# DLRM tower: five transpose groups per tile, and a last round with its own PSUM places and a reordered tail across TensorE, VectorE and ScalarE

A Trainium2 kernel in raw Bass, reviewed for correctness before it was run.

## The reference

~~~python
import numpy as np
import jax
import jax.numpy as jnp
def _softmax(x, axis=-1):
    return jax.nn.softmax(x, axis=axis)
def _gelu(x):
    return jax.nn.gelu(x, approximate=True)
def _silu(x):
    return jax.nn.silu(x)
def _sigmoid(x):
    return jax.nn.sigmoid(x)
def _layernorm(x, axis=-1, eps=1e-05):
    m = jnp.mean(x, axis=axis, keepdims=True)
    v = jnp.var(x, axis=axis, keepdims=True)
    return (x - m) / jnp.sqrt(v + eps)
def _scatter_add(tgt, idx, src, axis=0):
    return tgt.at[idx].add(src)
def _segment_sum(src, seg, n):
    return jax.ops.segment_sum(src, seg, n)
kernel_name = 'mk_dlrm_tower_d1_rec_r8_e07e4a'
def setup_inputs(seed: int=0):
    np.random.seed(seed)
    _w = jnp.asarray
    def _rec_inputs():
        import jax
        import jax.numpy as jnp
        _tk = jax.random.key(seed)
        dense_ctx = jax.random.normal(jax.random.fold_in(_tk, 190), (512, 16), jnp.float32)
        ids = jnp.stack([jax.random.randint(jax.random.fold_in(_tk, 200 + f), (512,), 0, v, jnp.int32) for f, v in enumerate([1250, 12500, 1250, 1250, 1000, 1000, 1000, 12500, 12500, 125000, 1000, 1250, 12500, 12500, 1000, 1250, 12500, 1250, 1000, 1250, 12500, 12500, 1000, 1000, 1000, 1250, 1250])], axis=1)
        tbl_0 = 0.05 * jax.random.normal(jax.random.fold_in(_tk, 500 + 0), (1250, 128), jnp.float32)
        tbl_1 = 0.05 * jax.random.normal(jax.random.fold_in(_tk, 500 + 1), (12500, 128), jnp.float32)
        tbl_2 = 0.05 * jax.random.normal(jax.random.fold_in(_tk, 500 + 2), (1250, 128), jnp.float32)
        tbl_3 = 0.05 * jax.random.normal(jax.random.fold_in(_tk, 500 + 3), (1250, 128), jnp.float32)
        tbl_4 = 0.05 * jax.random.normal(jax.random.fold_in(_tk, 500 + 4), (1000, 128), jnp.float32)
        tbl_5 = 0.05 * jax.random.normal(jax.random.fold_in(_tk, 500 + 5), (1000, 128), jnp.float32)
        tbl_6 = 0.05 * jax.random.normal(jax.random.fold_in(_tk, 500 + 6), (1000, 128), jnp.float32)
        tbl_7 = 0.05 * jax.random.normal(jax.random.fold_in(_tk, 500 + 7), (12500, 128), jnp.float32)
        tbl_8 = 0.05 * jax.random.normal(jax.random.fold_in(_tk, 500 + 8), (12500, 128), jnp.float32)
        tbl_9 = 0.05 * jax.random.normal(jax.random.fold_in(_tk, 500 + 9), (125000, 128), jnp.float32)
        tbl_10 = 0.05 * jax.random.normal(jax.random.fold_in(_tk, 500 + 10), (1000, 128), jnp.float32)
        tbl_11 = 0.05 * jax.random.normal(jax.random.fold_in(_tk, 500 + 11), (1250, 128), jnp.float32)
        tbl_12 = 0.05 * jax.random.normal(jax.random.fold_in(_tk, 500 + 12), (12500, 128), jnp.float32)
        tbl_13 = 0.05 * jax.random.normal(jax.random.fold_in(_tk, 500 + 13), (12500, 128), jnp.float32)
        tbl_14 = 0.05 * jax.random.normal(jax.random.fold_in(_tk, 500 + 14), (1000, 128), jnp.float32)
        tbl_15 = 0.05 * jax.random.normal(jax.random.fold_in(_tk, 500 + 15), (1250, 128), jnp.float32)
        tbl_16 = 0.05 * jax.random.normal(jax.random.fold_in(_tk, 500 + 16), (12500, 128), jnp.float32)
        tbl_17 = 0.05 * jax.random.normal(jax.random.fold_in(_tk, 500 + 17), (1250, 128), jnp.float32)
        tbl_18 = 0.05 * jax.random.normal(jax.random.fold_in(_tk, 500 + 18), (1000, 128), jnp.float32)
        tbl_19 = 0.05 * jax.random.normal(jax.random.fold_in(_tk, 500 + 19), (1250, 128), jnp.float32)
        tbl_20 = 0.05 * jax.random.normal(jax.random.fold_in(_tk, 500 + 20), (12500, 128), jnp.float32)
        tbl_21 = 0.05 * jax.random.normal(jax.random.fold_in(_tk, 500 + 21), (12500, 128), jnp.float32)
        tbl_22 = 0.05 * jax.random.normal(jax.random.fold_in(_tk, 500 + 22), (1000, 128), jnp.float32)
        tbl_23 = 0.05 * jax.random.normal(jax.random.fold_in(_tk, 500 + 23), (1000, 128), jnp.float32)
        tbl_24 = 0.05 * jax.random.normal(jax.random.fold_in(_tk, 500 + 24), (1000, 128), jnp.float32)
        tbl_25 = 0.05 * jax.random.normal(jax.random.fold_in(_tk, 500 + 25), (1250, 128), jnp.float32)
        tbl_26 = 0.05 * jax.random.normal(jax.random.fold_in(_tk, 500 + 26), (1250, 128), jnp.float32)
        _rk = jax.random.fold_in(_tk, 7)
        W_top1 = 0.0521996 * jax.random.normal(jax.random.fold_in(_tk, 801), (367, 512), jnp.float32)
        W_top2 = 0.0441942 * jax.random.normal(jax.random.fold_in(_tk, 802), (512, 256), jnp.float32)
        W_top3 = 0.0625 * jax.random.normal(jax.random.fold_in(_tk, 803), (256, 1), jnp.float32)
        b_top1 = jnp.zeros((512,), jnp.float32)
        b_top2 = jnp.zeros((256,), jnp.float32)
        return (dense_ctx, ids, tbl_0, tbl_1, tbl_2, tbl_3, tbl_4, tbl_5, tbl_6, tbl_7, tbl_8, tbl_9, tbl_10, tbl_11, tbl_12, tbl_13, tbl_14, tbl_15, tbl_16, tbl_17, tbl_18, tbl_19, tbl_20, tbl_21, tbl_22, tbl_23, tbl_24, tbl_25, tbl_26, W_top1, b_top1, W_top2, b_top2, W_top3)
    dense_ctx, ids, tbl_0, tbl_1, tbl_2, tbl_3, tbl_4, tbl_5, tbl_6, tbl_7, tbl_8, tbl_9, tbl_10, tbl_11, tbl_12, tbl_13, tbl_14, tbl_15, tbl_16, tbl_17, tbl_18, tbl_19, tbl_20, tbl_21, tbl_22, tbl_23, tbl_24, tbl_25, tbl_26, W_top1, b_top1, W_top2, b_top2, W_top3 = _rec_inputs()
    def _L0_rec_setup():
        import jax, jax.numpy as jnp
        import numpy as np
        key = jax.random.key(seed)
        B, F, D = (2048, 27, 128)
        inputs = jax.random.normal(key, (B, F, D), dtype=jnp.float32)
        return {'inputs': inputs, 'num_feas': F}
    _L0_rec_all = _L0_rec_setup()
    _L0_rec_in = {k: v for k, v in _L0_rec_all.items() if k in ()}
    del _L0_rec_all
    return {'dense_ctx': dense_ctx, 'ids': ids, 'tbl_0': tbl_0, 'tbl_1': tbl_1, 'tbl_2': tbl_2, 'tbl_3': tbl_3, 'tbl_4': tbl_4, 'tbl_5': tbl_5, 'tbl_6': tbl_6, 'tbl_7': tbl_7, 'tbl_8': tbl_8, 'tbl_9': tbl_9, 'tbl_10': tbl_10, 'tbl_11': tbl_11, 'tbl_12': tbl_12, 'tbl_13': tbl_13, 'tbl_14': tbl_14, 'tbl_15': tbl_15, 'tbl_16': tbl_16, 'tbl_17': tbl_17, 'tbl_18': tbl_18, 'tbl_19': tbl_19, 'tbl_20': tbl_20, 'tbl_21': tbl_21, 'tbl_22': tbl_22, 'tbl_23': tbl_23, 'tbl_24': tbl_24, 'tbl_25': tbl_25, 'tbl_26': tbl_26, 'W_top1': W_top1, 'b_top1': b_top1, 'W_top2': W_top2, 'b_top2': b_top2, 'W_top3': W_top3}
def reference(dense_ctx, ids, tbl_0, tbl_1, tbl_2, tbl_3, tbl_4, tbl_5, tbl_6, tbl_7, tbl_8, tbl_9, tbl_10, tbl_11, tbl_12, tbl_13, tbl_14, tbl_15, tbl_16, tbl_17, tbl_18, tbl_19, tbl_20, tbl_21, tbl_22, tbl_23, tbl_24, tbl_25, tbl_26, W_top1, b_top1, W_top2, b_top2, W_top3):
    import jax
    import jax.numpy as jnp
    def _L0_rec_ref(inputs, num_feas):
        import jax, jax.numpy as jnp
        import numpy as np
        dot_products = jnp.einsum('bnd,bmd->bnm', inputs, inputs)
        r, c = np.tril_indices(num_feas, k=-1)
        flat_interactions = dot_products[:, c, r]
        return flat_interactions
    e = jnp.stack([tbl_0[ids[:, 0]], tbl_1[ids[:, 1]], tbl_2[ids[:, 2]], tbl_3[ids[:, 3]], tbl_4[ids[:, 4]], tbl_5[ids[:, 5]], tbl_6[ids[:, 6]], tbl_7[ids[:, 7]], tbl_8[ids[:, 8]], tbl_9[ids[:, 9]], tbl_10[ids[:, 10]], tbl_11[ids[:, 11]], tbl_12[ids[:, 12]], tbl_13[ids[:, 13]], tbl_14[ids[:, 14]], tbl_15[ids[:, 15]], tbl_16[ids[:, 16]], tbl_17[ids[:, 17]], tbl_18[ids[:, 18]], tbl_19[ids[:, 19]], tbl_20[ids[:, 20]], tbl_21[ids[:, 21]], tbl_22[ids[:, 22]], tbl_23[ids[:, 23]], tbl_24[ids[:, 24]], tbl_25[ids[:, 25]], tbl_26[ids[:, 26]]], axis=1)
    z = _L0_rec_ref(e, 27)
    z = z.reshape(z.shape[0], -1)
    h = jnp.concatenate([z, dense_ctx], axis=1)
    h = jnp.maximum(h @ W_top1 + b_top1, 0.0)
    h = jnp.maximum(h @ W_top2 + b_top2, 0.0)
    y = h @ W_top3
    return y
_drawn_inputs = setup_inputs
def setup_inputs(seed=0):
    import zlib
    import numpy as np
    out = dict(_drawn_inputs(seed))
    spreads = {'b_top1': (0.0, 0.1), 'b_top2': (0.0, 0.1)}
    factors = {}
    for name, (base, spread) in spreads.items():
        noise = np.random.default_rng([zlib.crc32(name.encode()), seed]).standard_normal(out[name].shape)
        drawn = base * np.exp(spread * noise) if base else spread * noise
        out[name] = jnp.asarray(drawn.astype(out[name].dtype))
    for name, factor in factors.items():
        out[name] = (out[name] * factor).astype(out[name].dtype)
    return out
~~~

## The kernel before

This version passed the check below.

~~~python
import numpy as np
import concourse.bass as bass
from concourse import mybir
from contextlib import ExitStack
B = 512
F = 27
D = 128
ND = 16
H1, H2 = 512, 256
P = 128
T = B // P
SLOT = 32
GS = P // SLOT
GROUPS = P // GS
UNIT = 8
UNITS = GROUPS // UNIT
GM = (GS - 1) * SLOT + F
US = UNIT * GS
Q = P // SLOT
BANK = 512
HALF = (F - 1) // 2
MERGED = HALF + 1
K1 = -(-MERGED // Q)
DENSE_Q, DENSE_K = Q - 1, MERGED - K1 * (Q - 1)
ROWS_OH = 1000
CH = 8
CR = ROWS_OH // CH
ONEHOT = [4, 5, 6, 10, 14, 18, 22, 23, 24]
X = len(ONEHOT)
NT = 3
GATHERED = [f for f in range(F) if f not in ONEHOT]
NG = len(GATHERED)
ORDER = ONEHOT + GATHERED
TRANS = 4
TG = [(a, min(a + TRANS, NG - 1)) for a in range(0, NG - 1, TRANS)] + [(NG - 1, NG)]
NTG = len(TG)
MC = H1 // P
MC2 = H2 // P
WARM = 11
BETWEEN = [0, 2, 1, 1, 2, 1, 1, 1, 3]
EARLY_TR = sum(BETWEEN)
assert len(BETWEEN) == X
def fill_order():
    groups = [("tr", t, g) for t in range(T) for g in range(NTG)]
    order = []
    for n in range(X):
        order.append(("oh", n))
        order += groups[:BETWEEN[n]]
        groups = groups[BETWEEN[n]:]
    return order + groups
def tower(nc, ids, ids_t, dense_t, tbls, w1, w2, cols, pick, y):
    fp32, f32r, bf16, i32, u16 = (mybir.dt.float32, mybir.dt.float32r, mybir.dt.bfloat16, mybir.dt.int32,
                                  mybir.dt.uint16)
    ALU = mybir.AluOpType
    ACT = mybir.ActivationFunctionType
    FILLS = fill_order()
    FILL_NO = {w: i for i, w in enumerate(FILLS)}
    EARLY = FILLS[:X + EARLY_TR]
    def bank(i):
        return i % 4 if i < len(EARLY) else i % 2
    def before(i):
        return next((j for j in range(i - 1, -1, -1) if bank(j) == bank(i)), None)
    def taker(i):
        return "act" if i < len(EARLY) or i % 2 else "dve"
    def taken_of(i):
        return sum(taker(j) == taker(i) for j in range(i + 1))
    with ExitStack() as ctx:
        def sb(name, shape, dt=fp32):
            return ctx.enter_context(nc.sbuf_tensor(name, shape, dt))
        def pb(name, shape):
            return ctx.enter_context(nc.psum_tensor(name, shape, fp32))
        def sem(name):
            return ctx.enter_context(nc.semaphore(name))
        ids_sb = sb("ids_sb", [P, T, F], i32)
        ids_bc = sb("ids_bc", [CR, NT, B], i32)
        table = sb("table", [CR, NT, CH * D])
        high = sb("high", [CR, 2, CH * D], f32r)
        low = sb("low", [CR, 2, CH * D], f32r)
        onehot = sb("onehot", [CR, 2, CH, B], f32r)
        row_int = sb("row_int", [P, CH], i32)
        row_no = sb("row_no", [P, CH])
        emb = sb("emb", [P, T, NG, D])
        embT = sb("embT", [P, T, P, SLOT])
        ident = sb("ident", [P, P], bf16)
        dots = sb("dots", [P, T, 2, K1, P])
        pick_sb = sb("pick_sb", [P, K1], i32)
        w1_sb = sb("w1_sb", [P, K1, H1])
        w2_sb = sb("w2_sb", [P, MC, H2])
        cols_sb = sb("cols_sb", [P, MC + 2 * MC2])
        b1_sb = cols_sb[:, 0:MC]
        b2_sb = cols_sb[:, MC:MC + MC2]
        w3_sb = cols_sb[:, MC + MC2:MC + 2 * MC2]
        h1 = sb("h1", [P, MC, 2 * P])
        h2 = sb("h2", [P, MC2, 2 * P])
        y_sb = sb("y_sb", [1, B])
        fill = pb("fill", [P, 4, BANK])
        gram = [pb(f"gram{i}", [P, UNIT, P]) for i in range(2)]
        layer = [fill[:, 2 + i, :] for i in range(2)]
        emb_h = emb[:].bitcast(bf16).rearrange("p t n (d h) -> p t n h d", h=2)
        fill_h = fill[:].bitcast(bf16).rearrange("p i (n h b) -> p i n h b", h=2, b=P)
        fill_u = fill[:].bitcast(u16).rearrange("p i (n h b) -> p i b n h", h=2, b=P)
        embT_u = embT[:].bitcast(u16).rearrange("p t b (s h) -> p t b s h", h=2)
        ids_in = sem("ids_in")
        idsbc_in = [sem(f"idsbc_in{n}") for n in range(X)]
        table_in = [sem(f"table_in{n}") for n in range(X)]
        w1_in = sem("w1_in")
        rest_in = sem("rest_in")
        dense_in = sem("dense_in")
        gathered = [[sem(f"gathered{t}_{g}") for g in range(NTG)] for t in range(T)]
        row_made = sem("row_made")
        row_ready = sem("row_ready")
        ident_zero = sem("ident_zero")
        ident_ready = sem("ident_ready")
        zeros_ready = sem("zeros_ready")
        gram_zero = sem("gram_zero")
        dots_zero = sem("dots_zero")
        onehot_ready = sem("onehot_ready")
        high_ready = sem("high_ready")
        low_ready = sem("low_ready")
        filled = sem("filled")
        taken_v = sem("taken_v")
        taken_a = sem("taken_a")
        gram_ready = sem("gram_ready")
        dots_a = sem("dots_a")
        dots_v = sem("dots_v")
        merged = sem("merged")
        layer1_ready = sem("layer1_ready")
        h1_a = sem("h1_a")
        h1_v = sem("h1_v")
        layer2_ready = sem("layer2_ready")
        h2_a = sem("h2_a")
        h2_v = sem("h2_v")
        layer3_ready = sem("layer3_ready")
        y_ready = sem("y_ready")
        y_out = sem("y_out")
        block = ctx.enter_context(nc.Block())
        @block.sync
        def _(sp):
            sp.dma_start(ids_sb[:], ids.rearrange("(t p) f -> p t f", p=P)).then_inc(ids_in, 16)
            for n, f in enumerate(ONEHOT):
                if n == NT:
                    sp.dma_start(w1_sb[:], w1).then_inc(w1_in, 16)
                if n >= NT:
                    sp.wait_ge(filled, FILL_NO[("oh", n - NT)] + 1)
                sp.dma_start(ids_bc[:, n % NT, :], ids_t[f:f + 1, :].broadcast_to([CR, B])).then_inc(idsbc_in[n], 16)
                sp.dma_start(table[:, n % NT, :], tbls[f].rearrange("(p c) d -> p (c d)", c=CH)).then_inc(
                    table_in[n], 16)
            sp.dma_start(w2_sb[:], w2.rearrange("(c p) n -> p c n", p=P)).then_inc(rest_in, 16)
            sp.dma_start(cols_sb[:], cols).then_inc(rest_in, 16)
            sp.dma_start(pick_sb[:], pick).then_inc(rest_in, 16)
            sp.wait_ge(dots_zero, 1)
            sp.dma_start(dots[DENSE_Q * SLOT:DENSE_Q * SLOT + ND, :, 0, DENSE_K, :],
                         dense_t.rearrange("n (t b) -> n t b", t=T)).then_inc(dense_in, 16)
            sp.wait_ge(y_ready, 3)
            sp.dma_start(y, y_sb[:, :]).then_inc(y_out, 16)
            sp.wait_ge(y_out, 16)
        @block.gpsimd
        def _(pool):
            nc.gpsimd.iota(row_int[:], pattern=[[1, CH]], base=0, channel_multiplier=CH).then_inc(row_made, 1)
            nc.gpsimd.memset(ident[:], 0.0).then_inc(ident_zero, 1)
            pool.wait_ge(ident_zero, 1)
            nc.gpsimd.affine_select(out=ident[:], in_=ident[:], compare_op=ALU.not_equal, fill=1.0, base=0,
                                    pattern=[[-1, P]], channel_multiplier=1).then_inc(ident_ready, 1)
            pool.wait_ge(ids_in, 16)
            for t in range(T):
                for g, (a, e) in enumerate(TG):
                    for n in range(a, e):
                        f = GATHERED[n]
                        nc.gpsimd.indirect_dma_start(
                            out=emb[:, t, n, :], out_offset=None, in_=tbls[f],
                            in_offset=bass.IndirectOffsetOnAxis(ap=ids_sb[:, t, f:f + 1], axis=0),
                        ).then_inc(gathered[t][g], 16)
        def take_fill(eng, copy, taken, what):
            i = FILL_NO[what]
            eng.wait_ge(filled, i + 1)
            if what[0] == "oh":
                copy(embT[:, :, :, what[1]].rearrange("p t b -> p (t b)"), fill[:, bank(i), :]).then_inc(taken, 1)
            else:
                _, t, g = what
                a, e = TG[g]
                copy(embT_u[:, t, :, X + a:X + e, :], fill_u[:, bank(i), :, 0:e - a, :]).then_inc(taken, 1)
        def take_unit(eng, copy, taken, t, u, samples):
            i = t * UNITS + u
            eng.wait_ge(gram_ready, i + 1)
            for s in samples:
                for q in range(Q):
                    nk = min(K1, MERGED - K1 * q)
                    c = F * s + K1 * q
                    one = gram[i % 2][SLOT * s:SLOT * (s + 1), :, c:c + nk]
                    src = bass.AP(tensor=one.tensor, offset=one.offset, ap=[one.ap[0], one.ap[1], [HALF, 2], one.ap[2]])
                    dst = dots[SLOT * q:SLOT * (q + 1), t, :, 0:nk, u * US:(u + 1) * US].rearrange(
                        "p h k (g s) -> p s g h k", s=GS)[:, s]
                    last = copy(dst, src)
            last.then_inc(taken, 1)
        @block.vector
        def _(dve):
            def make_onehot(n):
                if n >= 2:
                    dve.wait_ge(filled, FILL_NO[("oh", n - 2)] + 1)
                dve.wait_ge(idsbc_in[n], 16)
                for c in range(CH):
                    nc.vector.tensor_scalar(onehot[:, n % 2, c, :], ids_bc[:, n % NT, :], row_no[0:CR, c:c + 1], None,
                                            ALU.is_equal).then_inc(onehot_ready, 1)
                dve.wait_ge(high_ready, 2 * n + 2)
                nc.vector.tensor_tensor(low[:, n % 2, :], table[:, n % NT, :], high[:, n % 2, :].bitcast(fp32),
                                        ALU.subtract).then_inc(low_ready, 1)
            def take_transposes(*groups):
                for t, g in groups:
                    if taker(FILL_NO[("tr", t, g)]) == "dve":
                        take_fill(dve, nc.vector.tensor_copy, taken_v, ("tr", t, g))
            def take_products(t, between={}):
                for u in range(UNITS):
                    i = t * UNITS + u
                    take_transposes(*between.get(u, ()))
                    take_unit(dve, nc.vector.tensor_copy, dots_v, t, u, (2, 3))
                    dve.wait_ge(dots_v, i + 1)
                    dve.wait_ge(dots_a, i + 1)
                    b = slice(u * US, (u + 1) * US)
                    nc.vector.copy_predicated(dots[:, t, 0, :, b], pick_sb[:].unsqueeze(2).broadcast_to([P, K1, US]),
                                              dots[:, t, 1, :, b]).then_inc(merged, 1)
            def take_layer1(r, t0, t1):
                n = (t1 - t0) * P
                dve.wait_ge(layer1_ready, 2 * r + 2)
                for m in (2, 3):
                    nc.vector.tensor_scalar(h1[:, m, 0:n], layer[1][:, (m - 2) * n:(m - 1) * n], b1_sb[:, m:m + 1],
                                            0.0, ALU.add, ALU.max).then_inc(h1_v, 1)
            def take_layer2(r, t0, t1):
                n = (t1 - t0) * P
                dve.wait_ge(layer2_ready, 2 * r + 2)
                nc.vector.tensor_scalar(h2[:, 1, 0:n], layer[1][:, 0:n], b2_sb[:, 1:2], 0.0, ALU.add,
                                        ALU.max).then_inc(h2_v, 1)
            def take_layer3(r, t0, t1):
                n = (t1 - t0) * P
                dve.wait_ge(layer3_ready, r + 1)
                nc.vector.tensor_copy(y_sb[:, t0 * P:t1 * P], layer[0][0:1, 2 * P:2 * P + n]).then_inc(y_ready, 1)
            nc.vector.memset(embT[:, :, :, F:SLOT].rearrange("p t b s -> p (t b) s"), 0.0).then_inc(zeros_ready, 1)
            dve.wait_ge(row_made, 1)
            nc.vector.tensor_copy(row_no[:], row_int[:]).then_inc(row_ready, 1)
            dve.wait_ge(row_ready, 1)
            for n in range(X):
                make_onehot(n)
            dve.wait_ge(rest_in, 48)
            dve.wait_ge(dense_in, 16)
            take_products(0)
            take_products(1, {0: [(2, 0)], 2: [(2, 1)]})
            take_transposes((2, 2), (2, 3))
            take_layer1(0, 0, 2)
            take_transposes((2, 4), (2, 5))
            take_products(2, {1: [(3, 0)], 3: [(3, 1)]})
            take_layer2(0, 0, 2)
            take_layer3(0, 0, 2)
            take_transposes((3, 2), (3, 3))
            take_layer1(1, 2, 3)
            take_transposes((3, 4), (3, 5))
            take_products(3)
            take_layer2(1, 2, 3)
            take_layer3(1, 2, 3)
            take_layer1(2, 3, 4)
            take_layer2(2, 3, 4)
            take_layer3(2, 3, 4)
        @block.scalar
        def _(act):
            def take_transposes(*groups):
                for t, g in groups:
                    if taker(FILL_NO[("tr", t, g)]) == "act":
                        take_fill(act, nc.scalar.copy, taken_a, ("tr", t, g))
            def take_products(t, between={}):
                for u in range(UNITS):
                    take_transposes(*between.get(u, ()))
                    take_unit(act, nc.scalar.copy, dots_a, t, u, (0, 1))
            def take_layer1(r, t0, t1):
                n = (t1 - t0) * P
                act.wait_ge(layer1_ready, 2 * r + 1)
                for m in (0, 1):
                    nc.scalar.activation(h1[:, m, 0:n], layer[0][:, m * n:(m + 1) * n], ACT.Relu,
                                         bias=b1_sb[:, m:m + 1]).then_inc(h1_a, 1)
            def take_layer2(r, t0, t1):
                n = (t1 - t0) * P
                act.wait_ge(layer2_ready, 2 * r + 1)
                nc.scalar.activation(h2[:, 0, 0:n], layer[0][:, 0:n], ACT.Relu, bias=b2_sb[:, 0:1]).then_inc(h2_a, 1)
            def round_table(n):
                act.wait_ge(table_in[n], 16)
                if n >= 2:
                    act.wait_ge(filled, FILL_NO[("oh", n - 2)] + 1)
                half = CH * D // 2
                for a in (0, half):
                    nc.scalar.copy(high[:, n % 2, a:a + half], table[:, n % NT, a:a + half]).then_inc(high_ready, 1)
            act.wait_ge(ident_ready, 1)
            for i in range(2):
                nc.scalar.mul(gram[i][GM // SLOT * SLOT:P, :, :],
                              ident[GM // SLOT * SLOT:P, :].unsqueeze(1).broadcast_to([SLOT, UNIT, P]),
                              0.0).then_inc(gram_zero, 1)
            round_table(0)
            round_table(1)
            act.wait_ge(zeros_ready, 1)
            nc.scalar.copy(dots[DENSE_Q * SLOT:P, :, :, DENSE_K:K1, :].rearrange("p t h k b -> p (t h) (k b)"),
                           embT[DENSE_Q * SLOT:P, 0, 0:1, F:F + 1].broadcast_to(
                               [SLOT, 2 * T, (K1 - DENSE_K) * P])).then_inc(dots_zero, 1)
            for what in EARLY:
                take_fill(act, nc.scalar.copy, taken_a, what)
                if what[0] == "oh" and what[1] + 2 < X:
                    round_table(what[1] + 2)
            act.wait_ge(rest_in, 48)
            act.wait_ge(dots_zero, 1)
            take_products(0)
            take_products(1, {0: [(2, 0)], 2: [(2, 1)]})
            take_transposes((2, 2))
            take_layer1(0, 0, 2)
            take_transposes((2, 3), (2, 4), (2, 5))
            take_layer2(0, 0, 2)
            take_products(2, {1: [(3, 0)], 3: [(3, 1)]})
            take_transposes((3, 2))
            take_layer1(1, 2, 3)
            take_transposes((3, 3), (3, 4), (3, 5))
            take_layer2(1, 2, 3)
            take_products(3)
            take_layer1(2, 3, 4)
            take_layer2(2, 3, 4)
        @block.tensor
        def _(pe):
            def bank_free(i):
                j = before(i)
                if j is not None:
                    pe.wait_ge(taken_v if taker(j) == "dve" else taken_a, taken_of(j))
            def one_hot(n):
                i = FILL_NO[("oh", n)]
                bank_free(i)
                for c in range(CH):
                    if c % (CH // 2) == 0:
                        pe.wait_ge(high_ready, 2 * n + 1 + c // (CH // 2))
                    pe.wait_ge(onehot_ready, n * CH + c + 1)
                    nc.tensor.matmul(fill[:, bank(i), :], high[:, n % 2, c * D:(c + 1) * D], onehot[:, n % 2, c, :],
                                     start=(c == 0), stop=False)
                pe.wait_ge(low_ready, n + 1)
                for c in range(CH):
                    last = nc.tensor.matmul(fill[:, bank(i), :], low[:, n % 2, c * D:(c + 1) * D],
                                            onehot[:, n % 2, c, :], start=False, stop=(c == CH - 1))
                last.then_inc(filled, 1)
            def transposes(*groups):
                for t, g in groups:
                    i = FILL_NO[("tr", t, g)]
                    bank_free(i)
                    a, e = TG[g]
                    pe.wait_ge(gathered[t][g], 16 * (e - a))
                    for n in range(a, e):
                        for h in range(2):
                            last = nc.tensor.transpose(fill_h[:, bank(i), n - a, h, :], emb_h[:, t, n, h, :],
                                                       ident[:])
                    last.then_inc(filled, 1)
            def products(t, between={}):
                last_fill = max(FILL_NO[("tr", t, NTG - 1)], FILL_NO[("oh", X - 1)])
                for i in (last_fill - 1, last_fill):
                    pe.wait_ge(taken_v if taker(i) == "dve" else taken_a, taken_of(i))
                for u in range(UNITS):
                    i = t * UNITS + u
                    transposes(*between.get(u, ()))
                    if i >= 2:
                        pe.wait_ge(dots_a, i - 1)
                        pe.wait_ge(dots_v, i - 1)
                    for g in range(UNIT):
                        b = (u * UNIT + g) * GS
                        last = nc.tensor.matmul(gram[i % 2][0:GM, g, 0:GS * F],
                                                embT[:, t, b:b + GS, :].rearrange("p b s -> p (b s)")[:, 0:GM],
                                                embT[:, t, b:b + GS, 0:F], start=True, stop=True)
                    last.then_inc(gram_ready, 1)
            def layer1_part(m, t0, t1, a, e):
                n = (t1 - t0) * P
                at = m % 2 * n + (a - t0) * P
                pe.wait_ge(merged, UNITS * e)
                for k in range(K1):
                    last = nc.tensor.matmul(layer[m // 2][:, at:at + (e - a) * P], w1_sb[:, k, m * P:(m + 1) * P],
                                            dots[:, a:e, 0, k, :], start=(k == 0), stop=(k == K1 - 1))
                return last
            def layer1(r, t0, t1, *between):
                if r > 0:
                    pe.wait_ge(y_ready, r)
                for t in range(t0, t1):
                    for m in (0, 1):
                        last = layer1_part(m, t0, t1, t, t + 1)
                last.then_inc(layer1_ready, 1)
                layer1_part(2, t0, t1, t0, t1)
                transposes(*between)
                layer1_part(3, t0, t1, t0, t1).then_inc(layer1_ready, 1)
            def layer2(r, t0, t1, m2):
                n = (t1 - t0) * P
                pe.wait_ge(h1_a, 2 * r + 2)
                for m in range(MC):
                    if m == (2 if m2 == 0 else 0):
                        pe.wait_ge(h1_v, 2 * r + 2)
                    last = nc.tensor.matmul(layer[m2][:, 0:n], w2_sb[:, m, m2 * P:(m2 + 1) * P], h1[:, m, 0:n],
                                            start=(m == 0), stop=(m == MC - 1))
                last.then_inc(layer2_ready, 1)
            def layer3(r, t0, t1):
                n = (t1 - t0) * P
                for m2 in range(MC2):
                    pe.wait_ge(h2_a if m2 == 0 else h2_v, r + 1)
                    last = nc.tensor.matmul(layer[0][0:1, 2 * P:2 * P + n], w3_sb[:, m2:m2 + 1], h2[:, m2, 0:n],
                                            start=(m2 == 0), stop=(m2 == MC2 - 1))
                last.then_inc(layer3_ready, 1)
            pe.wait_ge(ident_ready, 1)
            for _ in range(WARM):
                nc.tensor.matmul(fill[:, 3, :].rearrange("p (r c) -> p r c", r=4), ident[:],
                                 ident[:].unsqueeze(1).broadcast_to([P, 4, P]), start=True, stop=True)
            for what in EARLY:
                if what[0] == "oh":
                    one_hot(what[1])
                else:
                    transposes(what[1:])
            pe.wait_ge(zeros_ready, 1)
            pe.wait_ge(gram_zero, 2)
            pe.wait_ge(dots_zero, 1)
            products(0)
            products(1, {0: [(2, 0)], 2: [(2, 1)]})
            transposes((2, 2))
            pe.wait_ge(w1_in, 16)
            pe.wait_ge(rest_in, 48)
            layer1(0, 0, 2, (2, 3))
            transposes((2, 4), (2, 5))
            layer2(0, 0, 2, 0)
            products(2, {1: [(3, 0)], 3: [(3, 1)]})
            layer2(0, 0, 2, 1)
            layer3(0, 0, 2)
            transposes((3, 2))
            layer1(1, 2, 3, (3, 3))
            transposes((3, 4), (3, 5))
            layer2(1, 2, 3, 0)
            products(3)
            layer2(1, 2, 3, 1)
            layer3(1, 2, 3)
            layer1(2, 3, 4)
            layer2(2, 3, 4, 0)
            layer2(2, 3, 4, 1)
            layer3(2, 3, 4)
def kernel(**inputs):
    import concourse.bacc as bacc
    from concourse.bass_utils import run_bass_kernel_spmd as run
    nc = bacc.Bacc("TRN2", target_bir_lowering=False, num_devices=1)
    arrays = {}
    def give(name, a):
        a = np.ascontiguousarray(a)
        arrays[name] = a
        return nc.dram_tensor(name, a.shape, mybir.dt.from_np(a.dtype), kind="ExternalInput").ap()
    w_top1 = np.asarray(inputs["W_top1"])
    w1 = np.zeros((P, K1, H1), w_top1.dtype)
    pick = np.zeros((P, K1), np.int32)
    for j in range(F):
        c = j if j < HALF else j - HALF
        for i in ((j + r) % F for r in range(1, HALF + 1)):
            hi, lo = max(ORDER[i], ORDER[j]), min(ORDER[i], ORDER[j])
            w1[SLOT * (c // K1) + i, c % K1] = w_top1[hi * (hi - 1) // 2 + lo]
            pick[SLOT * (c // K1) + i, c % K1] = j >= HALF
    w1[DENSE_Q * SLOT:DENSE_Q * SLOT + ND, DENSE_K] = w_top1[F * (F - 1) // 2:]
    ids = give("ids_dram", inputs["ids"])
    ids_t = give("ids_t_dram", np.asarray(inputs["ids"]).T)
    dense_t = give("dense_t_dram", np.asarray(inputs["dense_ctx"]).T)
    tbls = [give(f"tbl_{f}_dram", inputs[f"tbl_{f}"]) for f in range(F)]
    w1 = give("w1_dram", w1)
    w2 = give("w2_dram", inputs["W_top2"])
    columns = [np.asarray(inputs[n]).reshape(-1, P) for n in ("b_top1", "b_top2", "W_top3")]
    cols = give("cols_dram", np.concatenate(columns).T)
    pick = give("pick_dram", pick)
    y = nc.dram_tensor("y_dram", (B, 1), mybir.dt.float32, kind="ExternalOutput").ap()
    tower(nc, ids, ids_t, dense_t, tbls, w1, w2, cols, pick, y.rearrange("b o -> o b"))
    r = run(nc, [arrays], core_ids=[0])
    return r.results[0]["y_dram"]
~~~

## The change

The change cuts the gathered-embedding transposes from six groups per tile to five by packing the last two features together, and adjusts the early fill schedule to match. It gives the last MLP round (tile 3) its own PSUM places, in fill banks that the transposes no longer need and in the finished gram buffers. Its first layer can then start before the previous round's output has been taken. Layer 1 of the last round signals in three steps and layer 2 is split into halves, so that TensorE works while the other engines apply the biases and ReLU.

~~~diff
--- before.py
+++ after.py
@@ -31,14 +31,15 @@
 GATHERED = [f for f in range(F) if f not in ONEHOT]
 NG = len(GATHERED)
 ORDER = ONEHOT + GATHERED
 TRANS = 4
-TG = [(a, min(a + TRANS, NG - 1)) for a in range(0, NG - 1, TRANS)] + [(NG - 1, NG)]
+TG = [(a, min(a + TRANS, NG)) for a in range(0, NG, TRANS)]
 NTG = len(TG)
 MC = H1 // P
 MC2 = H2 // P
+LAST = 2
 WARM = 11
-BETWEEN = [0, 2, 1, 1, 2, 1, 1, 1, 3]
+BETWEEN = [0, 2, 1, 1, 1, 1, 1, 1, 2]
 EARLY_TR = sum(BETWEEN)
 assert len(BETWEEN) == X
 def fill_order():
     groups = [("tr", t, g) for t in range(T) for g in range(NTG)]
@@ -95,8 +96,16 @@
         y_sb = sb("y_sb", [1, B])
         fill = pb("fill", [P, 4, BANK])
         gram = [pb(f"gram{i}", [P, UNIT, P]) for i in range(2)]
         layer = [fill[:, 2 + i, :] for i in range(2)]
+        def sums1(r, m, n):
+            if r < LAST:
+                return layer[m // 2][:, m % 2 * n:(m % 2 + 1) * n]
+            return fill[:, (0, 0, 1, 3)[m], m % 2 * n:(m % 2 + 1) * n]
+        def sums2(r, m2, n):
+            return layer[m2][:, 0:n] if r < LAST else gram[m2][:, 0, 0:n]
+        def sums3(r, n):
+            return layer[0][0:1, 2 * P:2 * P + n] if r < LAST else gram[0][0:1, BANK // P, 0:n]
         emb_h = emb[:].bitcast(bf16).rearrange("p t n (d h) -> p t n h d", h=2)
         fill_h = fill[:].bitcast(bf16).rearrange("p i (n h b) -> p i n h b", h=2, b=P)
         fill_u = fill[:].bitcast(u16).rearrange("p i (n h b) -> p i b n h", h=2, b=P)
         embT_u = embT[:].bitcast(u16).rearrange("p t b (s h) -> p t b s h", h=2)
@@ -219,21 +228,21 @@
                     nc.vector.copy_predicated(dots[:, t, 0, :, b], pick_sb[:].unsqueeze(2).broadcast_to([P, K1, US]),
                                               dots[:, t, 1, :, b]).then_inc(merged, 1)
             def take_layer1(r, t0, t1):
                 n = (t1 - t0) * P
-                dve.wait_ge(layer1_ready, 2 * r + 2)
                 for m in (2, 3):
-                    nc.vector.tensor_scalar(h1[:, m, 0:n], layer[1][:, (m - 2) * n:(m - 1) * n], b1_sb[:, m:m + 1],
+                    dve.wait_ge(layer1_ready, 2 * r + (m if r == LAST else 2))
+                    nc.vector.tensor_scalar(h1[:, m, 0:n], sums1(r, m, n), b1_sb[:, m:m + 1],
                                             0.0, ALU.add, ALU.max).then_inc(h1_v, 1)
             def take_layer2(r, t0, t1):
                 n = (t1 - t0) * P
                 dve.wait_ge(layer2_ready, 2 * r + 2)
-                nc.vector.tensor_scalar(h2[:, 1, 0:n], layer[1][:, 0:n], b2_sb[:, 1:2], 0.0, ALU.add,
+                nc.vector.tensor_scalar(h2[:, 1, 0:n], sums2(r, 1, n), b2_sb[:, 1:2], 0.0, ALU.add,
                                         ALU.max).then_inc(h2_v, 1)
             def take_layer3(r, t0, t1):
                 n = (t1 - t0) * P
                 dve.wait_ge(layer3_ready, r + 1)
-                nc.vector.tensor_copy(y_sb[:, t0 * P:t1 * P], layer[0][0:1, 2 * P:2 * P + n]).then_inc(y_ready, 1)
+                nc.vector.tensor_copy(y_sb[:, t0 * P:t1 * P], sums3(r, n)).then_inc(y_ready, 1)
             nc.vector.memset(embT[:, :, :, F:SLOT].rearrange("p t b s -> p (t b) s"), 0.0).then_inc(zeros_ready, 1)
             dve.wait_ge(row_made, 1)
             nc.vector.tensor_copy(row_no[:], row_int[:]).then_inc(row_ready, 1)
             dve.wait_ge(row_ready, 1)
@@ -244,19 +253,18 @@
             take_products(0)
             take_products(1, {0: [(2, 0)], 2: [(2, 1)]})
             take_transposes((2, 2), (2, 3))
             take_layer1(0, 0, 2)
-            take_transposes((2, 4), (2, 5))
+            take_transposes((2, 4))
             take_products(2, {1: [(3, 0)], 3: [(3, 1)]})
             take_layer2(0, 0, 2)
             take_layer3(0, 0, 2)
-            take_transposes((3, 2), (3, 3))
+            take_transposes((3, 2), (3, 3), (3, 4))
             take_layer1(1, 2, 3)
-            take_transposes((3, 4), (3, 5))
             take_products(3)
             take_layer2(1, 2, 3)
+            take_layer1(2, 3, 4)
             take_layer3(1, 2, 3)
-            take_layer1(2, 3, 4)
             take_layer2(2, 3, 4)
             take_layer3(2, 3, 4)
         @block.scalar
         def _(act):
@@ -271,14 +279,14 @@
             def take_layer1(r, t0, t1):
                 n = (t1 - t0) * P
                 act.wait_ge(layer1_ready, 2 * r + 1)
                 for m in (0, 1):
-                    nc.scalar.activation(h1[:, m, 0:n], layer[0][:, m * n:(m + 1) * n], ACT.Relu,
+                    nc.scalar.activation(h1[:, m, 0:n], sums1(r, m, n), ACT.Relu,
                                          bias=b1_sb[:, m:m + 1]).then_inc(h1_a, 1)
             def take_layer2(r, t0, t1):
                 n = (t1 - t0) * P
                 act.wait_ge(layer2_ready, 2 * r + 1)
-                nc.scalar.activation(h2[:, 0, 0:n], layer[0][:, 0:n], ACT.Relu, bias=b2_sb[:, 0:1]).then_inc(h2_a, 1)
+                nc.scalar.activation(h2[:, 0, 0:n], sums2(r, 0, n), ACT.Relu, bias=b2_sb[:, 0:1]).then_inc(h2_a, 1)
             def round_table(n):
                 act.wait_ge(table_in[n], 16)
                 if n >= 2:
                     act.wait_ge(filled, FILL_NO[("oh", n - 2)] + 1)
@@ -305,16 +313,16 @@
             take_products(0)
             take_products(1, {0: [(2, 0)], 2: [(2, 1)]})
             take_transposes((2, 2))
             take_layer1(0, 0, 2)
-            take_transposes((2, 3), (2, 4), (2, 5))
+            take_transposes((2, 3), (2, 4))
             take_layer2(0, 0, 2)
             take_products(2, {1: [(3, 0)], 3: [(3, 1)]})
             take_transposes((3, 2))
             take_layer1(1, 2, 3)
-            take_transposes((3, 3), (3, 4), (3, 5))
+            take_transposes((3, 3), (3, 4))
+            take_products(3)
             take_layer2(1, 2, 3)
-            take_products(3)
             take_layer1(2, 3, 4)
             take_layer2(2, 3, 4)
         @block.tensor
         def _(pe):
@@ -362,40 +370,45 @@
                         last = nc.tensor.matmul(gram[i % 2][0:GM, g, 0:GS * F],
                                                 embT[:, t, b:b + GS, :].rearrange("p b s -> p (b s)")[:, 0:GM],
                                                 embT[:, t, b:b + GS, 0:F], start=True, stop=True)
                     last.then_inc(gram_ready, 1)
-            def layer1_part(m, t0, t1, a, e):
-                n = (t1 - t0) * P
-                at = m % 2 * n + (a - t0) * P
+            def layer1_part(r, m, t0, t1, a, e):
                 pe.wait_ge(merged, UNITS * e)
                 for k in range(K1):
-                    last = nc.tensor.matmul(layer[m // 2][:, at:at + (e - a) * P], w1_sb[:, k, m * P:(m + 1) * P],
-                                            dots[:, a:e, 0, k, :], start=(k == 0), stop=(k == K1 - 1))
+                    last = nc.tensor.matmul(sums1(r, m, (t1 - t0) * P)[:, (a - t0) * P:(e - t0) * P],
+                                            w1_sb[:, k, m * P:(m + 1) * P], dots[:, a:e, 0, k, :],
+                                            start=(k == 0), stop=(k == K1 - 1))
                 return last
-            def layer1(r, t0, t1, *between):
-                if r > 0:
+            def layer1(r, t0, t1, after_m1=(), after_m2=()):
+                if 0 < r < LAST:
                     pe.wait_ge(y_ready, r)
                 for t in range(t0, t1):
                     for m in (0, 1):
-                        last = layer1_part(m, t0, t1, t, t + 1)
+                        last = layer1_part(r, m, t0, t1, t, t + 1)
                 last.then_inc(layer1_ready, 1)
-                layer1_part(2, t0, t1, t0, t1)
-                transposes(*between)
-                layer1_part(3, t0, t1, t0, t1).then_inc(layer1_ready, 1)
+                transposes(*after_m1)
+                last = layer1_part(r, 2, t0, t1, t0, t1)
+                if r == LAST:
+                    last.then_inc(layer1_ready, 1)
+                transposes(*after_m2)
+                layer1_part(r, 3, t0, t1, t0, t1).then_inc(layer1_ready, 1)
+            def layer2_part(r, t0, t1, m2, ms):
+                n = (t1 - t0) * P
+                for m in ms:
+                    pe.wait_ge(h1_a if m < 2 else h1_v, 2 * r + m % 2 + 1)
+                    last = nc.tensor.matmul(sums2(r, m2, n), w2_sb[:, m, m2 * P:(m2 + 1) * P], h1[:, m, 0:n],
+                                            start=(m == 0), stop=(m == MC - 1))
+                return last
             def layer2(r, t0, t1, m2):
-                n = (t1 - t0) * P
                 pe.wait_ge(h1_a, 2 * r + 2)
-                for m in range(MC):
-                    if m == (2 if m2 == 0 else 0):
-                        pe.wait_ge(h1_v, 2 * r + 2)
-                    last = nc.tensor.matmul(layer[m2][:, 0:n], w2_sb[:, m, m2 * P:(m2 + 1) * P], h1[:, m, 0:n],
-                                            start=(m == 0), stop=(m == MC - 1))
-                last.then_inc(layer2_ready, 1)
+                if m2 == 1:
+                    pe.wait_ge(h1_v, 2 * r + 2)
+                layer2_part(r, t0, t1, m2, range(MC)).then_inc(layer2_ready, 1)
             def layer3(r, t0, t1):
                 n = (t1 - t0) * P
                 for m2 in range(MC2):
                     pe.wait_ge(h2_a if m2 == 0 else h2_v, r + 1)
-                    last = nc.tensor.matmul(layer[0][0:1, 2 * P:2 * P + n], w3_sb[:, m2:m2 + 1], h2[:, m2, 0:n],
+                    last = nc.tensor.matmul(sums3(r, n), w3_sb[:, m2:m2 + 1], h2[:, m2, 0:n],
                                             start=(m2 == 0), stop=(m2 == MC2 - 1))
                 last.then_inc(layer3_ready, 1)
             pe.wait_ge(ident_ready, 1)
             for _ in range(WARM):
@@ -413,24 +426,26 @@
             products(1, {0: [(2, 0)], 2: [(2, 1)]})
             transposes((2, 2))
             pe.wait_ge(w1_in, 16)
             pe.wait_ge(rest_in, 48)
-            layer1(0, 0, 2, (2, 3))
-            transposes((2, 4), (2, 5))
+            layer1(0, 0, 2, after_m2=[(2, 3)])
+            transposes((2, 4))
             layer2(0, 0, 2, 0)
             products(2, {1: [(3, 0)], 3: [(3, 1)]})
             layer2(0, 0, 2, 1)
             layer3(0, 0, 2)
             transposes((3, 2))
-            layer1(1, 2, 3, (3, 3))
-            transposes((3, 4), (3, 5))
+            layer1(1, 2, 3, after_m1=[(3, 3)], after_m2=[(3, 4)])
+            products(3)
             layer2(1, 2, 3, 0)
-            products(3)
             layer2(1, 2, 3, 1)
+            layer1(2, 3, 4)
             layer3(1, 2, 3)
-            layer1(2, 3, 4)
-            layer2(2, 3, 4, 0)
-            layer2(2, 3, 4, 1)
+            for ms in ((0, 1), (2, 3)):
+                for m2 in range(MC2):
+                    last = layer2_part(2, 3, 4, m2, ms)
+                    if ms[-1] == MC - 1:
+                        last.then_inc(layer2_ready, 1)
             layer3(2, 3, 4)
 def kernel(**inputs):
     import concourse.bacc as bacc
     from concourse.bass_utils import run_bass_kernel_spmd as run
~~~

## The check

The check is the build for the chip, then a run in the instruction-level simulator with its race detector on. The run must end, and the outputs must be finite and agree with the reference within bounds. The ways it can end:

A. it passes
B. a data race: two accesses to the same memory (SBUF, PSUM or DRAM) that nothing orders, a PSUM bank conflict among them
C. a semaphore race: a wait that different increments can meet, or an increment or clear that is not ordered with a wait and can change what the wait sees
D. deadlock or hang: instructions wait on each other for ever, whether the build finds the cycle, the simulator stops, or the run times out
E. NaN or inf turns up in an output or on the way
F. wrong values: finite, but they differ from the reference by more than the check allows
G. a read of memory that was never written or still holds another tile's data, or an access out of bounds
H. the build refuses the kernel: no space, an operand or instruction that the hardware rules do not allow, or a check of the builder such as low-precision accumulation
I. the chip stops the program with an error

## The review, before the run

**Fill schedule.** `TG` is now (0,4), (4,8), (8,12), (12,16), (16,18), so `NTG` is 5. `BETWEEN` sums to 10, which is two tiles. `EARLY` has 19 entries, and late fills are numbered 19 to 28. TensorE issues them in that order: (2,0)=19 through (3,4)=28, so `filled` matches `FILL_NO`. Late takers alternate, ScalarE on odd numbers and VectorE on even. Each engine's `take_transposes` calls reach its own fills in ascending order. The two-feature group waits for 32 on its semaphore, and its columns 25:27 stay below `F`. Safe.

**Banks 0 and 1 entering the last round.** `products(3)` waits for fills 27 and 28, that is `taken_a` >= 24 and `taken_v` >= 5. Both banks are therefore drained before `sums1(2, 0..2)` writes them. Safe.

**Semaphore counts.**
- `layer1_ready` reaches 2, 4, then 5, 6, 7. ScalarE waits for 1, 3, 5. VectorE waits for 2, 4, then 6 and 7.
- `layer2_ready` reaches 2, 4, 6 against waits of `2 * r + 1` and `2 * r + 2`.
- `h1_a` and `h1_v` reach 6. `layer2_part` waits for `2 * r + m % 2 + 1`, at most 6.
- `y_ready` still reaches 3.

**Deadlock.** ScalarE, VectorE and TensorE all put `products(3)` before layer 2 of round 1. VectorE takes layer 1 of round 2 before layer 3 of round 1, the order in which TensorE produces them. Inside `layer1(1)`, fill 28 needs fill 26 taken, and VectorE does that first. No cycle found.

**Gram reuse.** `sums2(2, ...)` and `sums3(2, ...)` overwrite gram banks. `merged` >= 16 follows VectorE's waits for `dots_v` and `dots_a` >= 16, so all gram reads are over. The interleaved layer 2 groups sit in `gram[0]` and `gram[1]`, so neither start flag clears the other's written bits. `sums3(2)` uses the second bank of `gram[0]`. Safe.

**h1 and h2 reuse.** Round 2 writes h1 after `layer1_ready` 5 or 6, which TensorE raises after its round 1 layer 2 reads. Round 2 writes h2 after `layer2_ready` 5 or 6, raised after `layer3(1)`. Safe.

**Bank 3, least trusted.** Round 1 leaves `sums2(1, 1)` in `layer[1][:, 0:128]`, which is fill bank 3. VectorE reads it in `take_layer2(1, 2, 3)`. Round 2 writes `sums1(2, 3)` into `fill[:, 3, 128:256]`, the same bank on all four quadrants.

In the old order `layer3(1, 2, 3)` came first, and its wait for `h2_v` >= 2 showed that VectorE had finished. `pe.wait_ge(y_ready, r)` followed. Now `layer1(2, 3, 4)` precedes `layer3(1, 2, 3)`, and `if 0 < r < LAST` drops the `y_ready` wait.

What remains before the m=3 matmuls is `pe.wait_ge(merged, UNITS * e)`, that is `merged` >= 16. VectorE raises the sixteenth `merged` at the end of `take_products(3)`, before its bank 3 read. Neither `layer2(1, ...)` nor the layer 1 matmuls into banks 0 and 1 wait on anything after that read. TensorE's write and VectorE's read of bank 3 are therefore unordered.

The columns differ, 0:128 against 128:256, so no bytes are shared. The Trainium skill's PSUM page requires ordering by bank and quadrant and says disjoint columns still collide. The old code kept to that: for rounds 1 and 2 its `y_ready` wait guarded columns 256 and up in `layer[0]` against new writes to 0:256 of that bank. Twelve matmuls run before the m=3 write, so values would probably survive. A detector that goes by ordering would still object.

**Bank 2.** `layer3(1)` waits for `h2_a` first, and nothing writes bank 2 afterwards. Safe.

**Numerics.** The arithmetic and accumulation order are unchanged.

A 0.27, B 0.65, C 0.02, D 0.02, E 0.005, F 0.015, G 0.005, H 0.01, I 0.005.

Forecast: B.

## The result

The version failed with a data race.

~~~text
PsumBankConflict: PSUM bank conflict (core 0): PE WRITE(fill) and the earlier DVE READ(fill) both use PSUM bank 3, partitions 0-31, and nothing orders them: the earlier instruction is DVE instruction #239 and engine PE is only synchronized with DVE instructions through #238. Two engines may not access one 2048-byte PSUM bank within the same 32-partition quadrant at the same time, reads included and whether or not their bytes overlap (here partitions 0-127 on DVE and 0-127 on PE): the bank is one single-ported RAM per partition and the hardware does not arbitrate. On trn2 the NEFF runs to completion and NRT reports TRAINIUM_NC_ERROR_TYPE_PSUM_COLLISION (NRT_EXEC_COMPLETED_WITH_ERR, code 1004), a colliding read can return corrupted data and a colliding Activation or DVE write is mostly dropped; measured for every pairing of a PE write, an Activation read or write and a DVE read or write in one block, clean across quadrants and across banks. Order the two with a semaphore wait, or put them on different banks. (neuron-cc's scheduler fences such pairs, in a pass concourse does not run; Tile serializes the accesses to each PSUM bank.)
Prior Instruction I-640 : DVE TensorScalarPtr wait:S[layer2_ready]>=4 out=[dt.float32@h2_set+256:[[512, 128], [1, 128]]] in=[dt.float32@fill_set+1536:[[2048, 128], [1, 128]], dt.float32@cols_sb_set+5:[[8, 128], [1, 1]], 0] op0=AluOpType.add reverse0=False op1=AluOpType.max reverse1=False apply_transpose=False is_tensor_scalar_addr=False is_scalar_tensor_tensor=False is_tensor_tensor_scan=False negate_second_output=False  update:S[h2_v]++1
Current Instruction I-1625 :  PE Matmult wait:S[merged]>=16 out=[dt.float32@fill_set+1664:[[2048, 128], [1, 128]]] in=[dt.float32@dots_set+3072:[[4096, 128], [1, 128]], dt.float32@w1_sb_set+384:[[2048, 128], [1, 128]]] start_tensor_calc=True stop_tensor_calc=False tile_size=(128, 128) tile_position=(0, 0) 
~~~

## The repair

A later version passed the same check. Against the failing version:

~~~diff
--- before.py
+++ after.py
@@ -100,7 +100,7 @@
         def sums1(r, m, n):
             if r < LAST:
                 return layer[m // 2][:, m % 2 * n:(m % 2 + 1) * n]
-            return fill[:, (0, 0, 1, 3)[m], m % 2 * n:(m % 2 + 1) * n]
+            return fill[:, m // 2, m % 2 * n:(m % 2 + 1) * n] if m < 3 else gram[1][:, BANK // P, 0:n]
         def sums2(r, m2, n):
             return layer[m2][:, 0:n] if r < LAST else gram[m2][:, 0, 0:n]
         def sums3(r, n):
~~~

## Why

The fault lies in where the last round puts its fourth layer-1 product, and in the waits that no longer stand before it.

**The two accesses**
- For round 2, `return fill[:, (0, 0, 1, 3)[m], m % 2 * n:(m % 2 + 1) * n]` puts m=3 in bank 3, columns 128:256.
- For round 1, `sums2(1, 1, 128)` is `layer[1][:, 0:128]`. `layer` is `fill[:, 2 + i, :]`, so this too is bank 3, columns 0:128.

The tool's addresses agree.
- **The DVE read** is at `fill_set+1536`, which is 3 × 512. Its wait `S[layer2_ready]>=4` is `2 * r + 2` at r=1. Its output `h2_set+256` is `h2[:, 1]`. It is the VectorE instruction of `take_layer2(1, 2, 3)`.
- **The PE write** is at `fill_set+1664`, which is 1536 + 128. Its weights at `w1_sb_set+384` give k=0 and m=3 (3 × 128). Its `dots_set+3072` is tile 3, at 1024 words per tile. It is the first matmul of part m=3 in `layer1(2, 3, 4)`.

**What orders them: nothing**
- On VectorE, `take_products(3)` ends with the sixteenth `merged` increment, and the bank 3 read of `take_layer2(1, 2, 3)` comes after it.
- On TensorE, `layer2(1, 2, 3, 1)` is followed by `layer1(2, 3, 4)`, whose strongest wait on VectorE is `pe.wait_ge(merged, UNITS * e)` with 4 × 4 = 16. That wait covers nothing after the sixteenth merge.
- The message says the same: PE is synchronised through DVE instruction #238, and the read is #239.

The old order had two protections. `layer3(1, 2, 3)` came before `layer1(2, 3, 4)` and waited for `h2_v` at 2, which this very read increments. `layer1` then waited for `y_ready` at 2. The change moves `layer3(1, 2, 3)` after `layer1(2, 3, 4)`, and `if 0 < r < LAST:` drops the second wait.

**The repair**
For m=3 the round-2 product goes to `gram[1][:, BANK // P, 0:n]`. `BANK // P` is 4 and a gram buffer holds 8 × 128 words, so this is the second bank of `gram[1]`. For m=0, 1, 2 the new expression gives the same places as before: bank 0, bank 0 and bank 1.

The existing wait is enough for the new place. The last readers of `gram[1]` are the copies of the sixteenth unit (i = 15, odd). VectorE waits for `dots_v` and `dots_a` at 16 before the sixteenth `merged`, so `merged` >= 16 on TensorE covers both engines' reads.

No other last-round sum lies in that bank. `sums2(2, 1, n)` is in the first bank of `gram[1]`, and `sums3(2, n)` is in the second bank of `gram[0]`. TensorE writing layer 2 into `gram[1]` while VectorE reads the m=3 sums therefore uses two different banks.

This cures the conflict rather than silencing the check, because no last-round matmul writes bank 3 any more. The reordered tail stays, and the repaired version passed.

**What has nothing to do with it**
The five transpose groups, `BETWEEN`, the split of layer 2 and the three-step `layer1_ready` are all unchanged in the passing version.

A wait on `h2_v` at 2 before the m=3 part should also order the pair, at the cost of a possible stall; not run. The failing run does not show whether its outputs would have been right.

## On a chip

It can do harm: the Trainium skill's page "PSUM — Partial Sum Buffer" says two engines in one bank and quadrant at once raise `PSUM_COLLISION` even on disjoint columns, and colliding reads mostly return wrong data; here a wrong read would enter `h2` and then tile 2's outputs. Whether the two meet in time is not shown: by the code, twelve matmuls of parts 0 to 2 run between the `merged` wait and the write, which is a margin and not an order.

## The review in hindsight

The review was right in cause, place and letter. The deciding step was to map both places to bank 3 and then list what stands before the m=3 matmuls: "What remains before the m=3 matmuls is `pe.wait_ge(merged, UNITS * e)`, that is `merged` >= 16." It then placed the sixteenth increment before the VectorE read, which is the boundary the tool reports between #238 and #239.

It also did not let disjoint columns excuse the pair, and it did not take the twelve intervening matmuls for an order.

Its proof that the gram reads are over once `merged` reaches 16 is the same argument that makes the repair's new place safe.

## What to carry to other kernels

When a stage is moved ahead of another, or a wait is dropped for one round, list every ordering the old position gave, including waits that belonged to the stage now placed later. For each PSUM write, name every other engine's last read or write in the whole bank, not of the same columns alone, and find the increment that shows it complete and the wait that meets that increment before the write. A semaphore raised by the right engine proves nothing about what that engine does after the increment. When choosing a new place, look for one whose last accesses a wait already made shows complete, and then check what else uses that bank from there on.
